# A change to a kernel

A Trainium2 kernel in raw Bass. Each change is traced through the code before it is run; then its result is given, and at the end why.

## The inputs

From the reference program:

~~~python
kernel_name = 'mk_gnn_resnorm_d4_gnn_r8_11df9a'
~~~

The reference program's inputs, by name, type and shape:

~~~text
x: float32 [6250, 64]
src: int32 [206250]
dst: int32 [206250]
edge_attr_64: float32 [206250, 64]
node_vec1: float32 [6250, 1]
node_vec1_n2: float32 [6250, 1]
L0_gnn_ps_w: float32 [1, 64]
L1_gnn_W1_l: float32 [64, 64]
L1_gnn_b1: float32 [64]
L1_gnn_W1_r: float32 [64, 64]
L1_gnn_W2_l: float32 [64, 64]
L1_gnn_b2: float32 [64]
L1_gnn_W2_r: float32 [64, 64]
L2_gnn_W_self: float32 [64, 64]
L2_gnn_b_self: float32 [64]
L2_gnn_W_s2d: float32 [64, 64]
L2_gnn_b_s2d: float32 [64]
L2_gnn_W_d2s: float32 [64, 64]
L2_gnn_b_d2s: float32 [64]
L3_gnn_W1: float32 [64, 256]
L3_gnn_b1: float32 [256]
L3_gnn_W2: float32 [256, 64]
L3_gnn_b2: float32 [64]
L3_gnn_eps: float32 [1]
~~~

## The kernel

This version passes the check below. Parts that the changes do not touch are left out, as marked.

~~~python
from contextlib import ExitStack
import concourse.bass as bass
from concourse import mybir
F32 = mybir.dt.float32
BF16 = mybir.dt.bfloat16
I32 = mybir.dt.int32
F16 = mybir.dt.float16
FP8 = mybir.dt.float8e4
ALU = mybir.AluOpType
ACT = mybir.ActivationFunctionType
AX = mybir.AxisListType.X
P = 128
N, E, D = 6250, 206250, 64
BN = 125
NB = N // BN
WN = 5
WB = BN // WN
WGRP = -(-NB * WB // P)
WT = 2
WE = WT * P
KW = NB * WN
BT = 34
BE = BT * P
TAIL = E - (E // P) * P
# ... lines 25 to 30 stand in the diff
LN_EPS = 1e-5
MOST = 15.0
HW = 3 * D
XW = 2 * D + 1
XP = XW + 1
LOW = 4096.0
PITCH = P
RING = 5
OG = 5
LG = 7
OR = 5
NT = SAMP
DUP = 65536.0
class Count:
    def __init__(self, sem):
        self.sem, self.base, self.n = sem, 0, 0
    def __call__(self, ins, by=1):
        ins.then_inc(self.sem, by)
# ... lines 49 to 51 left out
    def now(self):
# ... lines 53 to 56 left out
        self.base, self.n = self.start + i * per if per else self.start, 0
    def leave(self, trips):
        assert self.n == self.per, (self.n, self.per)
        self.base, self.n = self.start + trips * self.per, 0
def build(nc, x_t, cj_t, ci_t, src, dst, samples, edge_attr, ps_w, w1, b1, w2, b2, w3, w3o, b3s, b3i, b3o,
# ... lines 62 to 71 left out
    at_dram = nc.dram_tensor("at_dram", (NB, P, NB * PITCH // 2), BF16).ap()
    a_dram = nc.dram_tensor("a_dram", (NB, P, NB * PITCH // 2), BF16).ap()
    with ExitStack() as ctx:
        def sb(name, shape, dt, c=ctx):
            return c.enter_context(nc.sbuf_tensor(name, shape, dt))
        def sem(name):
            return ctx.enter_context(nc.semaphore(name))
        iota_key = sb("iota_key", [P, KW], BF16)
        iota_f = sb("iota_f", [P, BN + 3], F32)
        ident_f = sb("ident_f", [P, P], F32)
        ident_b = sb("ident_b", [P, P], BF16)
        thr_i = sb("thr_i", [P, TCOLS], I32)
        thr = sb("thr", [P, TCOLS], F32)
# ... lines 85 to 87 left out
        W1 = sb("W1", [P, D], F32)
        W2 = sb("W2", [P, D], F32)
        W3 = sb("W3", [P, D], F32)
        W3o = sb("W3o", [D, D], F32)
        W4a = sb("W4a", [D, 4 * D], F32)
        W4b = sb("W4b", [P, 2, D], F32)
        bias = sb("bias", [P, 6, D], F32)
        b4 = sb("b4", [P, 2], F32)
        ope = sb("ope", [P, 1], F32)
# ... lines 97 to 103 stand in the diff
        starts = sb("starts", [P, TCOLS], I32)
        bstart = sb("bstart", [P, 1], I32)
        base = sb("base", [P, NB], F32)
        nxt = sb("nxt", [P, TCOLS], F32)
        total = sb("total", [P, 2], F32)
        slow = sb("slow", [1, 1], I32)
# ... lines 110 to 112 left out
        with ExitStack() as early:
            EW = sb("EW", [P, 3, WGRP * WE], F32, early)
        XN = sb("XN", [P, 2, NB, XP], F16)
        with ExitStack() as lay0:
            OHW = sb("OHW", [P, OR * LG, BN], F32, lay0)
        XH = sb("XH", [P, NB, HW], BF16)
        RC = sb("RC", [BN, NB], F32)
        KEYT = sb("KEYT", [P, WT, WGRP * P], F32)
# ... lines 121 to 131 left out
        Z = sb("Z", [BN, RING, D], F32)
        R = sb("R", [BN, D], F32)
        with ExitStack() as pro:
            T1 = sb("T1", [P, WGRP, WE], F32, pro)
            T3 = sb("T3", [P, WGRP, WE], F32, pro)
# ... lines 137 to 143 left out
        pairs = sb("pairs", [P, RING, NB * PITCH // 2], BF16)
        slots = pairs[:, :, :].bitcast(FP8)
        with ExitStack() as lay0:
            KOH = sb("KOH", [P, OR * WT * OG, KW], BF16, lay0)
            LOH = sb("LOH", [P, OR * WT * OG, P], BF16, lay0)
            ea = sb("ea", [P, 2, BT, D], F32, lay0)
            G = sb("G", [P, 2, BT, D], F32, lay0)
# ... lines 151 to 163 left out
        g_idx = sb("g_idx", [P, 3], I32)
# ... lines 165 to 167 left out
        GA = sb("GA", [BN, RING, HW], F32)
        OUTS = sb("OUTS", [BN, NB, D], F32)
        MX = sb("MX", [BN, RING, 2 * D], F32)
        MO = sb("MO", [BN, RING, D], F32)
        AG = sb("AG", [BN, D + 2], F32)
        AL = sb("AL", [BN, RING, D], F32)
        AC = sb("AC", [BN, 2, RING], F32)
        TS = sb("TS", [P, 2, P], F32)
        H1 = sb("H1", [P, 2, BN], F32)
        PS = ctx.enter_context(nc.psum_tensor("PS", [P, 8, 512], F32))
# ... lines 178 to 191 stand in the diff
        order_in, wst_stored, next_in = sem("order_in"), sem("wst_stored"), sem("next_in")
        total_ready = sem("total_ready")
        total_sum = sem("total_sum")
        slow_ready = sem("slow_ready")
        gz = {n: sem("gen_" + n) for n in ("start", "prep", "edge", "step", "index", "dot", "sig", "msg", "sum",
                                           "added", "next", "block_in", "mv", "sd", "x1", "mask")}
# ... lines 198 to 203 stand in the diff
        checked = sem("checked")
        over_kept = sem("over_kept")
        split_ready = sem("split_ready")
        pool_step = sem("pool_step")
# ... lines 208 to 223 left out
        x3_ready = sem("x3_ready")
        slot_in = [sem(f"slot_in{u}") for u in range(RING)]
        slot_used = [sem(f"slot_used{u}") for u in range(RING)]
        agg_taken = sem("agg_taken")
        row_ready = sem("row_ready")
        mt_ready = sem("mt_ready")
        ts_ready = sem("ts_ready")
        h1_ready = sem("h1_ready")
        h1_out = sem("h1_out")
        o_ready = sem("o_ready")
        o_taken = sem("o_taken")
        out_ready = sem("out_ready")
        out_stored = sem("out_stored")
        V = {}
# ... lines 238 to 240 left out
        GR, LR = WB // OG, -(-BT // LG)
# ... lines 242 to 249 left out
        NG = NB // RING
        PREPS = [NG + 1] + [NG + 1] * 5
        F_OF = {0: 0, 1: 1, 3: 2, 4: 3}
        TS0 = {0: 0, 1: NB, 3: 2 * NB, 4: 4 * NB}
# ... lines 254 to 259 left out
        X_NEED = (NB, 2 * NB, 3 * NB, 3 * NB, 4 * NB)
        def settled(e):
            e.sem_inc(settled_waits, 1)
        def need(e, s, v):
            if not isinstance(v, int) or v > 0:
                e.wait_ge(s, v)
        block = ctx.enter_context(nc.Block())
        @block.vector
        def _(e):
            st = Count(dve_step)
            def step(ins, wait=True):
                v = st(ins)
                if wait:
                    e.wait_ge(dve_step, v)
                return v
            def mark(c, ins, by=1):
                v = c(ins, by)
                e.wait_ge(c.sem, v)
            e.wait_ge(iota_done, 2)
            step(e.tensor_copy(iota_key[:, :], iota_i[:, :]), False)
            step(e.tensor_copy(iota_f[:, :], iota_i[:, 0:BN + 3]), False)
# ... lines 281 to 294 stand in the diff
            step(e.tensor_tensor(ytile[:, :, :], XS[:, :, :], cj[:, :].unsqueeze(2).to_broadcast([BN, NB, D]), ALU.mult), False)
            V["y"] = st.now
            e.wait_ge(in_w, 16 * 15)
            step(e.tensor_scalar(W3[0:D, :], W3[0:D, :], 0.5, None, ALU.mult), False)
            step(e.tensor_scalar(W3o[:, :], W3o[:, :], 0.5, None, ALU.mult), False)
            step(e.tensor_scalar(ope[:, :], ope[:, :], 1.0, None, ALU.add), False)
            step(e.tensor_tensor(bias[:, 3, :], bias[:, 3, :], bias[:, 4, :], ALU.add))
            step(e.scalar_tensor_tensor(bias[:, 2, :], bias[:, 3, :], 0.5, bias[:, 2, :], ALU.mult, ALU.add))
            e.wait_ge(low_in, 16 * TCOLS)
            step(e.tensor_copy(low, low_i))
            step(e.tensor_tensor(low, low, thr[:, :].unsqueeze(2).to_broadcast([P, TCOLS, P]), ALU.is_lt))
            step(e.tensor_reduce(below[:, :], low, AX, ALU.add))
            step(e.scalar_tensor_tensor(below[:, :], rowf[:, :], float(P), below[:, :], ALU.mult, ALU.add))
            step(e.tensor_copy(starts[:, :], below[:, :]), False)
            step(e.tensor_scalar(bstart[:, :], below[:, WGRP:TCOLS], float(E - BE), None, ALU.min))
            V["starts"] = st.now
            e.wait_ge(win_in, 16 * 2 * WGRP)
# ... lines 312 to 353 left out
            def normed(to, last=None):
                e.wait_ge(sd_ready, mvr.now)
                step(e.reciprocal(lnrs[:, 0:1], lnsd[:, 0:1]))
                ins = e.tensor_scalar(to, Z[:, 0, :], lnmv[:, 0, 0:1], lnrs[:, 0:1], ALU.subtract, ALU.mult)
# ... lines 358 to 380 left out
            def build_turn(i, first=False):
                for b in range(2):
# ... lines 383 to 389 left out
                    for g in range(GR):
                        n = b * GR + g
                        need(e, win_ready, NBK * (2 * GR * i + n - OR + 1))
                        for w in range(OG):
                            for h in range(WT):
                                t = (n % OR * OG + w) * WT + h
                                W = g * OG + w
                                e.tensor_scalar(KOH[:, t, :], iota_key[:, :], keyc[:, b, h, W:W + 1], None, ALU.is_equal)
                                ins = e.tensor_scalar(LOH[:, t, :], iota_key[:, 0:P], loc[:, b, h, W:W + 1], None, ALU.is_equal)
                        ohr(ins)
# ... lines 400 to 402 left out
                    for g in range(LR):
                        n = b * LR + g
                        need(e, ow_used, 2 * LR * i + n - OR + 1)
                        for q in range(min(LG, BT - g * LG)):
                            t = g * LG + q
                            ins = e.tensor_scalar(OHW[:, (n % OR) * LG + q, :], iota_f[:, 0:BN], dlc[:, b, t:t + 1],
                                                  pac[:, b, t:t + 1], ALU.is_equal, ALU.mult)
                        owr(ins)
                        if g == 1 and not (first and b == 0):
                            rows_stats(j - 1, 1 - b)
            build_turn.grow = (2 * 7, 2, 2, 0, 0, 0, 0, 0, 2, 2 * GR, 2 * LR, 2)
            build_turn(0, True)
            loop(NB // 2 - 1, lambda i: build_turn(i + 1), build_turn.grow)
# ... lines 416 to 422 stand in the diff
            step(e.memset(total[:, 1:2], 1.0))
# ... lines 424 to 429 stand in the diff
            def gstep(ins):
                e.wait_ge(gz["step"], gs(ins))
                settled(e)
            def general_sums(c, swap, count):
                gstep(e.memset(g_msg[:, :], 0.0))
                gstep(e.memset(GA[:, :, :], 0.0))
                e.sem_inc(gz["start"], 1)
                with e.Fori(0, NT) as t:
                    gs.enter(t, 12 if c == 0 else 10)
                    n = NT * c + t + 1
                    e.wait_ge(gz_in[c], 48 * (t + 1))
                    if c == 0:
                        e.wait_ge(gz["edge"], 16 * (t + 1))
                    settled(e)
                    gstep(e.tensor_copy(g_farf[:, :], g_far[:, :]))
                    gstep(e.tensor_copy(g_nearf[:, :], g_near[:, :]))
                    gstep(e.tensor_copy(g_rowf[:, :], g_row[:, :]))
                    gstep(e.tensor_scalar(g_c[:, 0:1], (g_farf if swap else g_nearf)[:, :], N - 0.5, None, ALU.is_lt))
                    gstep(e.tensor_scalar(g_idx[:, 0:1], g_farf[:, :], N - 1.0, None, ALU.min))
                    gstep(e.tensor_scalar(g_idx[:, 1:2], g_nearf[:, :], N - 1.0, None, ALU.min))
                    gstep(e.tensor_scalar(g_same[:, :], g_rowf[:, :], g_nearf[:, 0:1], None, ALU.is_equal))
                    gstep(e.tensor_tensor(g_tmp[:, :], g_same[:, :], g_before[:, :], ALU.mult))
                    gstep(e.tensor_reduce(g_c[:, 1:2], g_tmp[:, :], AX, ALU.add))
                    e.scalar_tensor_tensor(g_idx[:, 2:3], g_c[:, 1:2], DUP, g_nearf[:, :], ALU.mult, ALU.add).then_inc(gz["index"], 1)
                    if c == 0:
                        gstep(e.tensor_tensor(g_edge[:, :], g_edge[:, :], psw[:, :], ALU.mult))
                        e.tensor_reduce(g_c[:, 2:3], g_edge[:, :], AX, ALU.add).then_inc(gz["dot"], 1)
                        e.wait_ge(gz["sig"], t + 1)
                        settled(e)
                        gstep(e.tensor_tensor(g_c[:, 3:4], g_c[:, 2:3], g_c[:, 0:1], ALU.mult))
                    weight = g_c[:, 3:4] if c == 0 else g_c[:, 0:1]
                    if count:
                        gstep(e.tensor_copy(g_msg[:, 2 * D:2 * D + 1], g_c[:, 0:1]))
                    else:
                        gstep(e.memset(g_msg[:, 2 * D:2 * D + 1], 0.0))
                    e.wait_ge(gz_rows[c], 32 * (t + 1))
                    settled(e)
                    e.tensor_scalar(g_msg[:, 0:D], g_got[:, :], weight, None, ALU.mult).then_inc(gz["msg"], 1)
                    e.wait_ge(gz["sum"], n)
                    settled(e)
                    e.tensor_tensor(g_acc[:, :], g_acc[:, :], PS[:, 6, 0:HW], ALU.add).then_inc(gz["added"], 1)
                    e.wait_ge(gz["added"], n)
                    gs.leave(NT)
            with e.If(general > 0):
                general_sums(0, False, False)
                with e.Fori(0, NB) as j:
# ... lines 476 to 486 left out
                    e.sem_inc(gz["x1"], 1)
# ... lines 488 to 510 left out
            def group_in(p, g, odd):
# ... lines 512 to 515 left out
                e.wait_ge(slot_used[RING - 1], NG * p + g + 1)
# ... lines 517 to 523 left out
            def finish(p, j, u, prev):
                n = {0: 0, 1: 1, 3: 2, 4: 5}[p]
                if prev and p != 0:
                    up = (u - 1) % RING
                    e.wait_ge(sd_ready, mvr.now)
                    v = step(e.reciprocal(lnrs[:, up:up + 1], lnsd[:, up:up + 1]), False)
                e.wait_ge(o_ready, NB * F_OF[p] + j + 1)
# ... lines 531 to 534 left out
                if prev:
                    e.wait_ge(dve_step, v)
# ... lines 537 to 544 left out
            for p in range(5):
                def turn(g, gather, fin, odd=0, p=p, first=False):
                    for u in range(RING):
                        if gather and p != 3:
                            e.wait_ge(slot_used[u], NG * p + g + 1)
                            gather_in(p, RING * g + u, u)
                        if fin:
                            finish(p, RING * (g - 1) + u, u, not (first and u == 0))
                    if gather and p == 3:
                        group_in(p, g, odd)
# ... lines 555 to 557 left out
                turn(1, True, p != 2, 1, first=True)
                grow = tuple(RING * n for n in GROW[p]) + (0,) * 4
                if p == 3:
                    grow = tuple(2 * n for n in (grow[0] + GROUP_STEPS,) + grow[1:])
                    def both(i):
                        turn(2 * i + 2, True, True, 0)
                        turn(2 * i + 3, True, True, 1)
                    loop(NG // 2 - 1, both, grow)
                else:
                    loop(NG - 2, lambda i: turn(i + 2, True, p != 2), grow)
                if p != 2:
                    turn(NG, False, True)
                if p in (1, 3, 4):
                    e.wait_ge(sd_ready, mvr.now)
                    step(e.reciprocal(lnrs[:, RING - 1:RING], lnsd[:, RING - 1:RING]))
                    normalise(p, NB - 1, RING - 1)
# ... lines 574 to 579 stand in the diff
            e.memset(lowt[:, :], LOW)
            e.memset(ident_f[:, :], 0.0).then_inc(iota_done, 1)
            e.wait_ge(iota_done, 1)
            e.affine_select(out=ident_f[:, :], in_=ident_f[:, :], compare_op=ALU.not_equal, fill=1.0,
                            base=0, pattern=[[-1, P]], channel_multiplier=1).then_inc(iota_done, 1)
            def gather(to, table, index, axis, s):
                e.indirect_dma_start(out=to, out_offset=None, in_=table,
                                     in_offset=bass.IndirectOffsetOnAxis(ap=index, axis=axis)).then_inc(s, 16)
            e.wait_ge(dve_step, V["rows"])
            for g in range(TCOLS):
                gather(low_i[:, g, :], dst_rows, rowi[:, g:g + 1], 0, low_in)
            e.wait_ge(dve_step, V["starts"])
            for g in range(WGRP):
                gather(WD[:, g, :], dst_flat, starts[:, g:g + 1], 1, win_in)
                gather(WS[:, g, :], src_flat, starts[:, g:g + 1], 1, win_in)
# ... lines 595 to 607 left out
            def general_sums(c):
                e.wait_ge(gz["start"], c + 1)
                e.wait_ge(gz["prep"], 16 * sum(PREPS[:c + 1]))
                e.sem_inc(gz["next"], 1)
                table = y_dram if c == 0 else row_dram
                with e.Fori(0, NT) as t:
                    n = NT * c + t + 1
                    e.wait_ge(gz["index"], n)
                    settled(e)
                    gather(g_got[:, :], table, g_idx[:, 0:1], 0, gz_rows[c])
                    gather(g_acc[:, :], sum_dram, g_idx[:, 1:2], 0, gz_rows[c])
                    e.wait_ge(gz["added"], n)
                    settled(e)
                    e.indirect_dma_start(out=sum_dram, out_offset=bass.IndirectOffsetOnAxis(ap=g_idx[:, 2:3], axis=0),
                                         in_=g_acc[:, :], in_offset=None, bounds_check=N - 1, oob_is_err=False).then_inc(gz_kept[c], 16)
                    e.wait_ge(gz_kept[c], 16 * (t + 1))
                    e.sem_inc(gz["next"], 1)
            with e.If(general > 0):
                e.memset(g_before[:, :], 1.0).then_inc(gz["mask"], 1)
                e.wait_ge(gz["mask"], 1)
                e.affine_select(out=g_before[:, :], in_=g_before[:, :], compare_op=ALU.is_gt, fill=0.0,
                                base=0, pattern=[[-1, P]], channel_multiplier=1).then_inc(gz["mask"], 1)
                e.wait_ge(gz["mask"], 2)
                general_sums(0)
            st, x3r = Count(pool_step), Count(x3_ready)
            for f, p in enumerate((0, 1, 3)):
# ... lines 634 to 637 left out
                with e.Fori(0, NB) as j:
# ... lines 639 to 644 left out
                    def step(ins):
                        e.wait_ge(pool_step, st(ins))
                        settled(e)
                    step(e.tensor_copy(to[:, 0:D], v))
                    step(e.tensor_tensor(RP[:, :], v, to[:, 0:D], ALU.subtract))
                    if p == 0:
                        step(e.tensor_copy(to[:, D:2 * D], RP[:, :]))
                        x3r(e.tensor_tensor(to[:, 2 * D:HW], RP[:, :], to[:, D:2 * D], ALU.subtract))
                    else:
                        x3r(e.tensor_tensor(to[:, D:2 * D], RP[:, :], lowt[:, :], ALU.mult))
                    e.wait_ge(x3_ready, NB * (f + 1) + j + 1)
                    st.leave(NB)
            with e.If(general > 0):
                general_sums(5)
            outv = out.rearrange("(b p) d -> p b d", p=BN)
            with e.Fori(0, NG) as g:
                e.wait_ge(out_ready, RING * (g + 1))
                e.dma_start(outv[:, bass.ds(RING * g, RING), :], OUTS[:, bass.ds(RING * g, RING), :]).then_inc(out_stored, 16)
# ... lines 663 to 669 stand in the diff
            e.dma_start(psw[:, :], ps_w.to_broadcast([P, D])).then_inc(in_w, 16)
            with nc.allow_non_contiguous_dma(reason="a bias as a column"):
                for to, frm in ((W1[:, :], w1), (W2[:, :], w2), (W3[:, :], w3), (W3o[:, :], w3o), (W4a[:, :], w4a),
                                (W4b[:, :, :], w4b.rearrange("(c k) n -> k c n", c=2)),
                                (b4[:, :], b4a.rearrange("(c k) -> k c", c=2))):
                    e.dma_start(to, frm).then_inc(in_w, 16)
            for n, v in enumerate((b1, b2, b3s, b3i, b3o, b4b)):
                e.dma_start(bias[:, n, :], v.rearrange("(a d) -> a d", a=1).to_broadcast([P, D])).then_inc(in_w, 16)
            e.dma_start(ope[:, :], eps.rearrange("(a d) -> a d", a=1).to_broadcast([P, 1])).then_inc(in_w, 16)
            k = E // P
            ordered = bass.AP(tensor=dst.tensor, offset=0, ap=[[k, P], [1, k + 1]])
            e.dma_start(dord[:, :], ordered).then_inc(order_in, 16)
            e.dma_start(dend[:, :], dst[k * P:E].rearrange("(a n) -> a n", a=1)).then_inc(order_in, 16)
            e.wait_ge(dve_step, V["y"])
            e.dma_start(y_dram.rearrange("(b p) d -> p b d", p=BN), ytile[:, :, :]).then_inc(y_stored, 16)
            e.wait_ge(dve_step, V["starts"])
            e.dma_start(bst_dram, bstart[0:NB + 2, :]).then_inc(bst_stored, 16)
            e.wait_ge(bst_stored, 16)
            def load_edges(i, b):
# ... lines 689 to 692 left out
                e.dma_start(srcc[:, b, :], src[bass.ds(first, BE)].rearrange("(p t) -> p t", t=BT)).then_inc(src_in[b], 16)
                need(e, ow_used, LR * (j - 1))
                e.dma_start(dstc[:, b, :], dst[bass.ds(first, BE)].rearrange("(p t) -> p t", t=BT)).then_inc(ed_in[b], 16)
                e.dma_start(ea[:, b, :, :], edge_attr[bass.ds(first, BE), :].rearrange("(p t) d -> p t d", t=BT)).then_inc(ed_in[b], 16)
            def store_turn(i):
                for b in range(2):
# ... lines 699 to 701 left out
                    e.dma_start(at_dram[bass.ds(j, 1), :, :].rearrange("a p n -> (a p) n"), pairs[:, b, :]).then_inc(at_stored[b], 16)
                    e.wait_ge(tr_out, TROUT * (j + 1))
                    e.dma_start(a_dram[bass.ds(j, 1), :, :].rearrange("a p n -> (a p) n"), pairs[:, 2 + b, :]).then_inc(a_stored[b], 16)
            load_edges(0, 0)
            with nc.allow_non_contiguous_dma(reason="starts in the order of the windows"):
                e.dma_start(wst_dram[0:WGRP * P, :].rearrange("(g p) a -> p (g a)", p=P), below[:, 0:WGRP]).then_inc(wst_stored, 16)
                e.dma_start(wst_dram[WGRP * P:WGRP * P + 1, :], below[P - 1:P, WGRP - 1:WGRP]).then_inc(wst_stored, 16)
                e.wait_ge(wst_stored, 32)
                e.dma_start(nxt[:, 0:WGRP], wst_dram[1:WGRP * P + 1, :].rearrange("(g p) a -> p (g a)", p=P)).then_inc(next_in, 16)
                e.dma_start(nxt[0:NB, WGRP:TCOLS], wst_dram[WB:WB * (NB + 1), :].rearrange("(p w) a -> p (w a)", w=WB)[:, 0:1]).then_inc(next_in, 16)
# ... lines 712 to 717 left out
            def load_turn(p, g):
                for u in range(RING):
                    need(e, slot_used[u], g + NG * p)
                    if p == 3:
                        rows = NB // RING
                        w = RING * PITCH // 2
                        to = pairs[:, u, :].rearrange("p (j n) -> p j n", n=w)
                        frm = a_dram[rows * u:rows * (u + 1), :, bass.ds(g * w, w)].rearrange("j p n -> p j n")
                    else:
                        to = pairs[:, u, :]
                        frm = at_dram[bass.ds(RING * g + u, 1), :, :].rearrange("a p n -> (a p) n")
                    e.dma_start(to, frm).then_inc(slot_in[u], 16)
            def general_sums(c, near, far):
                e.wait_ge(gz["start"], c + 1)
                for k in range(NG):
                    e.dma_start(sum_dram[k * RING * BN:(k + 1) * RING * BN, :].rearrange("(b p) d -> p b d", p=BN), GA[:, :, :]).then_inc(gz["prep"], 16)
                if c > 0:
                    rows = HS if c == 2 else XS
                    e.dma_start(row_dram.rearrange("(b p) d -> p b d", p=BN), rows[:, :, :]).then_inc(gz["prep"], 16)
                e.wait_ge(gz["prep"], 16 * sum(PREPS[:c + 1]))
                def edges(t, rows):
                    e.wait_ge(gz["next"], (NT + 1) * c + t + 1)
                    at = bass.ds(t * P, P)
                    e.dma_start(g_far[:, :], far[at].rearrange("(p a) -> p a", a=1)).then_inc(gz_in[c], 16)
                    e.dma_start(g_near[:, :], near[at].rearrange("(p a) -> p a", a=1)).then_inc(gz_in[c], 16)
                    e.dma_start(g_row[:, :], near[at].rearrange("(a p) -> a p", a=1).to_broadcast([P, P])).then_inc(gz_in[c], 16)
                    if c == 0:
                        e.dma_start(g_edge[0:rows, :], edge_attr[bass.ds(t * P, rows), :]).then_inc(gz["edge"], 16)
                with e.Fori(0, NT - 1) as t:
# ... lines 747 to 752 stand in the diff
                e.dma_start(XS[:, :, :], x_t).then_inc(gz["prep"], 16)
                general_sums(0, dst, src)
                e.dma_start(GA[:, 0, :], sum_dram[0:BN, :]).then_inc(gz["block_in"], 16)
                with e.Fori(1, NB) as j:
                    e.wait_ge(gz["x1"], j)
                    e.dma_start(GA[:, 0, :], sum_dram[bass.ds(j * BN, BN), :]).then_inc(gz["block_in"], 16)
                e.wait_ge(gz["x1"], NB)
            for p in range(5):
                with e.If(general > 0):
                    if p > 0:
                        e.wait_ge(x3_ready, X_NEED[p])
                    general_sums(p + 1, *((src, dst) if p == 3 else (dst, src)))
                    def sums_turn(g):
                        for u in range(RING):
                            need(e, slot_used[u], g + NG * p)
                            e.dma_start(GA[:, u, :], sum_dram[bass.ds((RING * g + u) * BN, BN), :]).then_inc(slot_in[u], 16)
                    sums_turn(0)
# ... lines 770 to 776 stand in the diff
        def _(e):
            for n, (a, h, items) in enumerate(batches):
                e.wait_ge(col_ready, n + 1)
                to = (KEYT, LOT)[a][:, h, items[0] * P:(items[-1] + 1) * P]
                e.activation(to, PS[:, n % 2, 0:len(items) * P], ACT.Copy).then_inc(col_out, 1)
            e.wait_ge(col_out, NBAT)
            e.wait_ge(dve_step, V["slots"])
            def windows(j, b):
                need(e, oh_ready, GR * (j - 1))
# ... lines 786 to 841 left out
            for p in (0, 1, 3, 4):
# ... lines 843 to 845 left out
                def out_turn(g, first, p=p, spread=spread):
                    for u in range(RING):
                        j = RING * g + u
                        e.wait_ge(mt_ready, NB * F_OF[p] + j + 1)
                        k = D if p == 4 else P
                        e.activation(TS[0:k, 0, 0:BN], PS[0:k, 6 if p == 3 else 5, 0:BN], ACT.Copy).then_inc(ts_ready, 1)
                        if p == 3:
                            e.activation(TS[0:D, 1, 0:BN], PS[0:D, 6, P:P + BN], ACT.Copy).then_inc(ts_ready, 1)
                        if p == 4:
                            e.wait_ge(h1_ready, j + 1)
                            for c in range(2):
                                e.activation(H1[:, c, :], PS[:, 6, c * P:c * P + BN], ACT.Identity, bias=b4[:, c:c + 1]).then_inc(h1_out, 1)
                        if p != 0 and not (first and u == 0):
                            spread(j - 1, (u - 1) % RING)
                out_turn(0, True)
                with e.Fori(1, NG) as g:
                    out_turn(g, False)
                if p != 0:
# ... lines 864 to 869 stand in the diff
                    e.wait_ge(col_out, n - 1)
                for k, it in enumerate(items):
                    frm = (T3, T1)[a][:, it, h * P:(h + 1) * P]
                    ins = e.transpose(PS[:, n % 2, k * P:(k + 1) * P], frm, ident_f[:, :])
                ins.then_inc(col_ready, 1)
            e.wait_ge(col_out, NBAT)
            def build_turn(i):
                for b in range(2):
                    j = 2 * i + b
                    for g in range(GR):
                        n = b * GR + g
                        e.wait_ge(oh_ready, GR * j + g + 1)
                        for k, ws in enumerate(BANKS):
                            need(e, win_out, WOUT * j + NBK * (g - 1) + k + 1)
                            for q, w in enumerate(ws):
                                for h in range(WT):
                                    t = (n % OR * OG + w) * WT + h
                                    ins = e.matmul(PS[:, k, q * KW:(q + 1) * KW], LOH[:, t, :], KOH[:, t, :], start=h == 0, stop=h == WT - 1)
                            ins.then_inc(win_ready, 1)
                    need(e, h0_taken, j - 1)
                    e.wait_ge(rows_in[b], 16 * BT * (i + 1))
                    for g in range(LR):
                        e.wait_ge(ow_ready, LR * j + g + 1)
                        for q in range(min(LG, BT - g * LG)):
                            t = g * LG + q
                            ins = e.matmul(PS[0:BN, 5 + b, 0:D], OHW[:, ((b * LR + g) % OR) * LG + q, :], G[:, b, t, :],
                                           start=t == 0, stop=t == BT - 1)
                        ins.then_inc(ow_used, 1)
                        e.wait_ge(win_out, WOUT * (j + 1))
                        for n in range(*TSPLIT[g:g + 2]):
                            need(e, tr_out, TROUT * j + n - 1)
                            settled(e)
                            bank = PS[:, 3 + (b * TROUT + n) % 2, :]
                            for k, h in enumerate(range(TB * n, min(TB * n + TB, NB))):
                                ins = e.matmul(bank[:, k * PITCH:(k + 1) * PITCH], slots[:, b, h * PITCH:(h + 1) * PITCH], ident_b[:, :],
                                               start=True, stop=True)
                            ins.then_inc(tr_ready, 1)
            build_turn(0)
            with e.Fori(0, NB // 2 - 1) as i:
                build_turn(i + 1)
            e.wait_ge(total_ready, 1)
            e.matmul(PS[0:1, 7, 0:1], total[:, 0:1], total[:, 1:2], start=True, stop=True).then_inc(total_sum, 1)
            e.wait_ge(slow_ready, 1)
            general = e.value_load(slow[0:1, 0:1], min_val=0, max_val=1)
            def general_sums(c):
                with e.Fori(0, NT) as t:
                    e.wait_ge(gz["msg"], NT * c + t + 1)
# ... lines 917 to 1012 stand in the diff
    from concourse.bass_utils import run_bass_kernel_spmd
    v = {k: np.asarray(a) for k, a in inputs.items()}
    def nodes(a):
        return np.ascontiguousarray(a.reshape(NB, BN, -1).transpose(1, 0, 2))
    def padded(a, fill):
        return np.concatenate([a, np.full(EP - E, fill, a.dtype)])
    arrays = {
        "x_t": nodes(v["x"]),
        "cj_t": nodes(v["node_vec1"])[:, :, 0],
# ... lines 1022 to 1028 stand in the diff
        "b1": v["L1_gnn_b1"],
        "w2": np.concatenate([v["L1_gnn_W2_l"].T, v["L1_gnn_W2_r"].T]),
        "b2": v["L1_gnn_b2"],
        "w3": np.concatenate([v["L2_gnn_W_s2d"], v["L2_gnn_W_self"]]),
# ... lines 1033 to 1042 left out
    arrays = {k: np.ascontiguousarray(a) for k, a in arrays.items()}
    nc = bacc.Bacc("TRN2", target_bir_lowering=False, num_devices=1)
    args = [nc.dram_tensor(k, a.shape, mybir.dt.from_np(a.dtype), kind="ExternalInput").ap() for k, a in arrays.items()]
    args.append(nc.dram_tensor("out", (N, D), F32, kind="ExternalOutput").ap())
    build(nc, *args)
    return run_bass_kernel_spmd(nc, [arrays], core_ids=[0]).results[0]["out"]
~~~

## The check

Each version is built for the chip and then run in the instruction-level simulator with its race detector on. The run must end, and the outputs must be finite and agree with the reference within bounds. A version can fail by a data race, a semaphore race, a deadlock, NaN or inf, wrong values, a read of memory that it has not written, or a refusal by the build. The simulator fills memory that was never written with NaN and refuses most reads of bytes that still belong to an earlier tile. The race detector takes semaphore waits and drains, with what follows from them, as order. Queue order serves between TensorE's matmuls and transposes, except in the row-tile case below; on another engine it does not order a compute instruction's write after an earlier compute instruction's read, whatever the distance. It also counts as data races, when nothing orders them, two engines on one PSUM bank and 32-partition quadrant, reads included; two matmuls from different row tiles of one tiling mode into one bank and quadrant; and two Pool instructions in which different Q7 cores both read or both write the same 16 partitions, the cores being counted from each operand's start partition. A wait on an engine's compute instruction covers its earlier compute instructions. Most reads of SBUF or PSUM bytes last written under another tensor's name are refused, padding included.

## Change 1, to the kernel above

~~~diff
--- before.py
+++ after.py
@@ -25,6 +25,7 @@
 ROWS = 1650
 EP = ROWS * P
 SAMP = -(-E // P)
+SCOLS = -(-SAMP // P)
 TCOLS = WGRP + 1
 FAR = 20000.0
 MAGIC = 12582912.0
@@ -97,7 +98,7 @@
         epsc = sb("epsc", [P, 1], F32)
         most = sb("most", [P, 1], F32)
         lowt = sb("lowt", [BN, D], F32)
-        cnt = sb("cnt", [P, TCOLS], F32)
+        ones_b = sb("ones_b", [P, 1], BF16)
         rowf = sb("rowf", [P, TCOLS], F32)
         rowi = sb("rowi", [P, TCOLS], I32)
         below = sb("below", [P, TCOLS], F32)
@@ -178,14 +179,19 @@
         win_of = [EW[:, k, :].rearrange("p (g e) -> p g e", e=WE) for k in range(3)]
         WDF, WSF, T2 = win_of
         WD, WS = WDF.bitcast(I32), WSF.bitcast(I32)
-        samp_i = T1[:, :, :].rearrange("p g e -> p (g e)")[:, 0:SAMP].bitcast(I32)
-        samp_f = T3[:, :, :].rearrange("p g e -> p (g e)")[:, 0:SAMP]
-        mask = EW[:, 2, 0:SAMP]
+        samp_i = T1[:, 0, 0:SCOLS].bitcast(I32)
+        samp_f = T1[:, 1, 0:SCOLS]
+        every_i = EW[:, 1, 0:TCOLS * P].bitcast(I32)
+        every = EW[:, 2, 0:TCOLS * P]
+        masks = [t[:, :, :, :].rearrange("p b t d -> p (b t d)").bitcast(BF16)[:, k * TCOLS * P:(k + 1) * TCOLS * P]
+                 for t in (ea, G) for k in range(2 * BT * D * 2 // (TCOLS * P))]
+        masks.append(T3[:, :, :].rearrange("p g e -> p (g e)").bitcast(BF16)[:, 0:TCOLS * P])
         low = EW[:, 0, 0:TCOLS * P].rearrange("p (g e) -> p g e", e=P)
         low_i = low.bitcast(I32)
         junk = slots[:, RING - 1, :]
         in_x, in_w, in_samp = sem("in_x"), sem("in_w"), sem("in_samp")
         iota_done = sem("iota_done")
+        counted = sem("counted")
         dve_step = sem("dve_step")
         settled_waits = sem("settled_waits")
         y_stored, bst_stored = sem("y_stored"), sem("bst_stored")
@@ -198,6 +204,7 @@
         gz_in, gz_rows, gz_kept = ([sem(f"gen_{n}{c}") for c in range(6)] for n in ("in", "rows", "kept"))
         low_in, win_in = sem("low_in"), sem("win_in")
         src_in = [sem("src_in0"), sem("src_in1")]
+        ahead_in = sem("ahead_in")
         ed_in = [sem("ed_in0"), sem("ed_in1")]
         dot_ready = sem("dot_ready")
         sig_ready = sem("sig_ready")
@@ -281,14 +288,17 @@
             step(e.tensor_copy(ident_b[:, :], ident_f[:, :]), False)
             step(e.tensor_copy(base[:, :], base_i[:, :]), False)
             step(e.memset(epsc[:, :], LN_EPS), False)
+            step(e.memset(ones_b[:, :], 1.0), False)
+            step(e.tensor_copy(every, every_i), False)
             step(e.memset(most[:, :], -MOST), False)
             step(e.tensor_copy(thr[:, :], thr_i[:, :]))
             e.wait_ge(in_samp, 16)
             step(e.tensor_copy(samp_f, samp_i))
-            for g in range(TCOLS):
-                step(e.tensor_scalar(mask, samp_f, thr[:, g:g + 1], None, ALU.is_lt))
-                step(e.tensor_reduce(cnt[:, g:g + 1], mask, AX, ALU.add))
-            step(e.tensor_scalar(rowf[:, :], cnt[:, :], 1.0, 0.0, ALU.subtract, ALU.max))
+            for c in range(SCOLS):
+                step(e.tensor_scalar(masks[c], every, samp_f[:, c:c + 1], None, ALU.is_gt), False)
+            V["masks"] = st.now
+            e.wait_ge(counted, 1)
+            step(e.tensor_scalar(rowf[:, :], PS[:, 0, 0:TCOLS], 1.0, 0.0, ALU.subtract, ALU.max))
             step(e.tensor_copy(rowi[:, :], rowf[:, :]))
             V["rows"] = st.now
             e.wait_ge(in_x, 48)
@@ -416,7 +426,6 @@
             rows_done(NB - 2)
             rows_stats(NB - 1, 1)
             rows_done(NB - 1)
-            step(e.memset(XH[:, :, :], 0.0))
             e.wait_ge(ed_in[0], 32 * (NB // 2 + 1))
             e.wait_ge(src_in[0], 16 * (NB // 2 + 1))
             e.wait_ge(over_kept, NB)
@@ -424,6 +433,7 @@
             e.tensor_reduce(total[:, 0:1], over[:, :], AX, ALU.add).then_inc(total_ready, 1)
             e.wait_ge(total_sum, 1)
             e.tensor_scalar(slow[:, :], PS[0:1, 7, 0:1], 0.0, None, ALU.is_gt).then_inc(slow_ready, 1)
+            step(e.memset(XH[:, :, :], 0.0))
             e.wait_ge(slow_ready, 1)
             general = e.value_load(slow[0:1, 0:1], min_val=0, max_val=1)
             gs = Count(gz["step"])
@@ -574,6 +584,8 @@
         @block.gpsimd
         def _(e):
             e.iota(iota_i[:, :], pattern=[[1, KW]], base=0, channel_multiplier=0)
+            e.iota(every_i[:, 0:WGRP * P], pattern=[[WN, WGRP * P]], base=0, channel_multiplier=0)
+            e.iota(every_i[:, WGRP * P:TCOLS * P], pattern=[[BN, P]], base=0, channel_multiplier=0)
             e.iota(base_i[:, :], pattern=[[BN, NB]], base=0, channel_multiplier=0)
             e.iota(thr_i[:, 0:WGRP], pattern=[[WN * P, WGRP]], base=0, channel_multiplier=WN)
             e.iota(thr_i[:, WGRP:TCOLS], pattern=[[0, 1]], base=0, channel_multiplier=BN)
@@ -663,7 +675,7 @@
             e.wait_ge(out_stored, 16 * NG)
         @block.sync
         def _(e):
-            e.dma_start(samp_i, samples.rearrange("(a s) -> a s", a=1).to_broadcast([P, SAMP])).then_inc(in_samp, 16)
+            e.dma_start(samp_i, samples).then_inc(in_samp, 16)
             e.dma_start(XS[:, :, :], x_t).then_inc(in_x, 16)
             e.dma_start(cj[:, :], cj_t).then_inc(in_x, 16)
             e.dma_start(ci[:, :], ci_t).then_inc(in_x, 16)
@@ -747,6 +759,8 @@
                     edges(t, P)
                 edges(NT - 1, E - (NT - 1) * P)
                 e.wait_ge(gz["next"], (NT + 1) * (c + 1))
+            for u in range(RING):
+                e.dma_start(pairs[:, u, :], at_dram[u, :, :]).then_inc(ahead_in, 16)
             e.wait_ge(slow_ready, 1)
             general = e.value_load(slow[0:1, 0:1], min_val=0, max_val=1)
             with e.If(general > 0):
@@ -770,7 +784,12 @@
                     with e.Fori(1, NG) as g:
                         sums_turn(g)
                 with e.Else():
-                    load_turn(p, 0)
+                    if p == 0:
+                        e.wait_ge(ahead_in, 16 * RING)
+                        for u in range(RING):
+                            e.sem_inc(slot_in[u], 16)
+                    else:
+                        load_turn(p, 0)
                     with e.Fori(0, NG - 1) as g:
                         load_turn(p, g + 1)
         @block.scalar
@@ -864,6 +883,11 @@
                     spread(NB - 1, RING - 1)
         @block.tensor
         def _(e):
+            e.wait_ge(dve_step, V["masks"])
+            for g in range(TCOLS):
+                for c in range(SCOLS):
+                    ins = e.matmul(PS[:, 0, g:g + 1], masks[c][:, g * P:(g + 1) * P], ones_b[:, :], start=c == 0, stop=c == SCOLS - 1)
+            ins.then_inc(counted, 1)
             e.wait_ge(dve_step, V["keys"])
             for n, (a, h, items) in enumerate(batches):
                 if n >= 2:
@@ -917,96 +941,129 @@
                     e.matmul(PS[:, 6, 0:HW], g_same[:, :], g_msg[:, :], start=True, stop=True).then_inc(gz["sum"], 1)
             with e.If(general > 0):
                 general_sums(0)
-            for p in range(5):
+            def parts(p):
                 x3 = X_IN[p]
                 wide = {0: XW, 1: HW, 2: 2 * D, 3: XW, 4: 2 * D}[p]
-                def turn(g, gather, fin, fast, odd=0, p=p, x3=x3, wide=wide):
+                f = F_OF.get(p)
+                ts = 2 if p == 3 else 1
+                turned = PS[:, 6 if p == 3 else 5, :]
+                def turn_input(g, u):
+                    j = RING * g + u
+                    if p == 1:
+                        e.wait_ge(row_ready, j + 1)
+                    else:
+                        e.wait_ge(agg_taken, NB * p + j + 1)
+                    need(e, ts_ready, TS0[p] + ts * j)
+                    if p == 4:
+                        settled(e)
+                        e.transpose(turned[0:D, 0:BN], MX[:, u, 0:D], ident_f[0:BN, 0:BN]).then_inc(mt_ready, 1)
+                    else:
+                        ins = e.transpose(turned[:, 0:BN], MX[:, u, :], ident_f[0:BN, 0:BN])
+                        if p == 3:
+                            ins = e.transpose(turned[0:D, P:P + BN], MO[:, u, :], ident_f[0:BN, 0:BN])
+                        ins.then_inc(mt_ready, 1)
+                def hidden(g, u):
+                    j = RING * g + u
+                    e.wait_ge(ts_ready, TS0[p] + j + 1)
+                    need(e, h1_out, 2 * j)
+                    for c in range(2):
+                        ins = e.matmul(PS[:, 6, c * P:c * P + BN], W4a[:, c * P:(c + 1) * P], TS[0:D, 0, 0:BN], start=True, stop=True)
+                    ins.then_inc(h1_ready, 1)
+                def output(g, u):
+                    j = RING * g + u
+                    need(e, o_taken, NB * f + j)
+                    o = PS[0:BN, 7, 0:D]
+                    if p == 4:
+                        e.wait_ge(h1_out, 2 * (j + 1))
+                        e.matmul(o, H1[:, 0, :], W4b[:, 0, :], start=True, stop=False)
+                        ins = e.matmul(o, H1[:, 1, :], W4b[:, 1, :], start=False, stop=True)
+                    else:
+                        e.wait_ge(ts_ready, TS0[p] + ts * (j + 1))
+                        W = (W1, W2, None, W3)[p]
+                        ins = e.matmul(o, TS[:, 0, 0:BN], W[:, :], start=True, stop=p != 3)
+                        if p == 3:
+                            ins = e.matmul(o, TS[0:D, 1, 0:BN], W3o[:, :], start=False, stop=True)
+                    ins.then_inc(o_ready, 1)
+                def ready(g, u):
+                    e.wait_ge(slot_in[u], 16 * (NG * p + g + 1))
+                    if p == 3:
+                        if u == 0:
+                            e.wait_ge(agg_taken, NB * p + (-2 if isinstance(g, int) and g == 0 else RING * (g - 1)))
+                    else:
+                        need(e, agg_taken, NB * p + RING * g + u - RING + 1)
+                    settled(e)
+                def products(u, a, b, fast, odd):
                     sums = group_sums(odd) if p == 3 else PS[:, 0:RING, :]
-                    turned = PS[:, 6 if p == 3 else 5, :]
-                    for u in range(RING):
-                        if fin:
-                            f = F_OF[p]
-                            j = RING * (g - 1) + u
-                            ts = 2 if p == 3 else 1
-                            if p == 1:
-                                e.wait_ge(row_ready, j + 1)
-                            else:
-                                e.wait_ge(agg_taken, NB * p + j + 1)
-                            need(e, ts_ready, TS0[p] + ts * j)
-                            if p == 4:
-                                settled(e)
-                                e.transpose(turned[0:D, 0:BN], MX[:, u, 0:D], ident_f[0:BN, 0:BN]).then_inc(mt_ready, 1)
-                            else:
-                                ins = e.transpose(turned[:, 0:BN], MX[:, u, :], ident_f[0:BN, 0:BN])
-                                if p == 3:
-                                    ins = e.transpose(turned[0:D, P:P + BN], MO[:, u, :], ident_f[0:BN, 0:BN])
-                                ins.then_inc(mt_ready, 1)
-                        if gather:
-                            e.wait_ge(slot_in[u], 16 * (NG * p + g + 1))
-                            if p == 3:
-                                if u == 0:
-                                    e.wait_ge(agg_taken, NB * p + (-2 if isinstance(g, int) and g == 0 else RING * (g - 1)))
-                            else:
-                                need(e, agg_taken, NB * p + RING * g + u - RING + 1)
-                            settled(e)
-                        def products(a, b):
-                            if not fast:
-                                if b == NB:
-                                    e.matmul(sums[0:BN, u, 0:wide], ident_f[0:BN, 0:BN], GA[:, u, 0:wide], start=True, stop=True).then_inc(slot_used[u], 1)
-                                return
-                            for n in range(a, b):
-                                if p == 3:
-                                    k, q = n // RING, n % RING
-                                    m = e.matmul(sums[:, q, 0:wide], slots[:, u, n * PITCH:(n + 1) * PITCH], x3[:, u * (NB // RING) + k, 0:wide],
-                                                 start=u == 0 and k == 0 and q % 2 == 0,
-                                                 stop=u == RING - 1 and k == NB // RING - 1 and (q % 2 == 1 or q == RING - 1))
-                                else:
-                                    m = e.matmul(sums[:, u, 0:wide], slots[:, u, n * PITCH:(n + 1) * PITCH], x3[:, n, 0:wide],
-                                                 start=n == 0, stop=n == NB - 1)
-                            if b == NB:
-                                m.then_inc(slot_used[u], 1)
-                        if gather:
-                            products(0, NB // 2)
-                        if fin and p == 4:
-                            e.wait_ge(ts_ready, TS0[p] + j + 1)
-                            need(e, h1_out, 2 * j)
-                            for c in range(2):
-                                ins = e.matmul(PS[:, 6, c * P:c * P + BN], W4a[:, c * P:(c + 1) * P], TS[0:D, 0, 0:BN], start=True, stop=True)
-                            ins.then_inc(h1_ready, 1)
-                        if gather:
-                            products(NB // 2, NB)
-                        if fin:
-                            need(e, o_taken, NB * f + j)
-                            o = PS[0:BN, 7, 0:D]
-                            if p == 4:
-                                e.wait_ge(h1_out, 2 * (j + 1))
-                                e.matmul(o, H1[:, 0, :], W4b[:, 0, :], start=True, stop=False)
-                                ins = e.matmul(o, H1[:, 1, :], W4b[:, 1, :], start=False, stop=True)
-                            else:
-                                e.wait_ge(ts_ready, TS0[p] + ts * (j + 1))
-                                W = (W1, W2, None, W3)[p]
-                                ins = e.matmul(o, TS[:, 0, 0:BN], W[:, :], start=True, stop=p != 3)
-                                if p == 3:
-                                    ins = e.matmul(o, TS[0:D, 1, 0:BN], W3o[:, :], start=False, stop=True)
-                            ins.then_inc(o_ready, 1)
+                    if not fast:
+                        if b == NB:
+                            e.matmul(sums[0:BN, u, 0:wide], ident_f[0:BN, 0:BN], GA[:, u, 0:wide], start=True, stop=True).then_inc(slot_used[u], 1)
+                        return
+                    for n in range(a, b):
+                        if p == 3:
+                            k, q = n // RING, n % RING
+                            last = u == RING - 1 and k == NB // RING - 1
+                            m = e.matmul(sums[:, q, 0:wide], slots[:, u, n * PITCH:(n + 1) * PITCH], x3[:, u * (NB // RING) + k, 0:wide],
+                                         start=u == 0 and k == 0 and q % 2 == 0, stop=last and (q % 2 == 1 or q == RING - 1))
+                        else:
+                            m = e.matmul(sums[:, u, 0:wide], slots[:, u, n * PITCH:(n + 1) * PITCH], x3[:, n, 0:wide],
+                                         start=n == 0, stop=n == NB - 1)
+                    if b == NB:
+                        m.then_inc(slot_used[u], 1)
+                return turn_input, hidden, output, ready, products
+            def turn(p, g, gather, fin, fast, odd=0):
+                turn_input, hidden, output, ready, products = parts(p)
+                for u in range(RING):
+                    if fin:
+                        turn_input(g - 1, u)
+                    if gather:
+                        ready(g, u)
+                        products(u, 0, NB // 2, fast, odd)
+                    if fin and p == 4:
+                        hidden(g - 1, u)
+                    if gather:
+                        products(u, NB // 2, NB, fast, odd)
+                    if fin:
+                        output(g - 1, u)
+            def change(p):
+                EARLY = NB - RING - 1
+                turn_input, _, output, _, _ = parts(p - 1)
+                _, _, _, ready, products = parts(p)
+                for u in range(RING):
+                    turn_input(NG - 1, u)
+                    ready(0, u)
+                    for a, b in ((0, NB // 2), (NB // 2, EARLY)):
+                        if u == 0:
+                            e.wait_ge(x3_ready, X_NEED[p] - NB + b)
+                        products(u, a, b, True, 0)
+                    output(NG - 1, u)
                 e.wait_ge(x3_ready, X_NEED[p])
-                def turns(fast, p=p, turn=turn):
-                    turn(0, True, False, fast)
-                    turn(1, True, p != 2, fast, 1)
-                    if p == 3:
-                        with e.Fori(0, NG // 2 - 1) as i:
-                            turn(2 * i + 2, True, True, fast, 0)
-                            turn(2 * i + 3, True, True, fast, 1)
-                    else:
-                        with e.Fori(0, NG - 2) as i:
-                            turn(i + 2, True, p != 2, fast)
-                    if p != 2:
-                        turn(NG, False, True, fast)
+                for u in range(RING):
+                    products(u, EARLY, NB, True, 0)
+            def turns(p, fast):
+                after_output = p in (1, 2, 4)
+                if fast and after_output:
+                    change(p)
+                else:
+                    if after_output:
+                        turn(p - 1, NG, False, True, fast)
+                    e.wait_ge(x3_ready, X_NEED[p])
+                    if not fast:
+                        general_sums(p + 1)
+                    turn(p, 0, True, False, fast)
+                turn(p, 1, True, p != 2, fast, 1)
+                if p == 3:
+                    with e.Fori(0, NG // 2 - 1) as i:
+                        turn(p, 2 * i + 2, True, True, fast, 0)
+                        turn(p, 2 * i + 3, True, True, fast, 1)
+                else:
+                    with e.Fori(0, NG - 2) as i:
+                        turn(p, i + 2, True, p != 2, fast)
+            for p in range(5):
                 with e.If(general > 0):
-                    general_sums(p + 1)
-                    turns(False)
+                    turns(p, False)
                 with e.Else():
-                    turns(True)
+                    turns(p, True)
+            turn(4, NG, False, True, True)
 def kernel(**inputs):
     import concourse.bacc as bacc
     import numpy as np
@@ -1022,7 +1079,7 @@
         "ci_t": nodes(v["node_vec1_n2"])[:, :, 0],
         "src_p": padded(v["src"], 0),
         "dst_p": padded(v["dst"], 2 * N),
-        "samples": v["dst"][::P],
+        "samples": np.concatenate([v["dst"][::P], np.full(SCOLS * P - SAMP, P * BN, v["dst"].dtype)]).reshape(P, SCOLS),
         "edge_attr": v["edge_attr_64"],
         "ps_w": v["L0_gnn_ps_w"],
         "w1": np.concatenate([v["L1_gnn_W1_l"].T, v["L1_gnn_W1_r"].T]),
~~~

### Trace

1. Hunks in order.
 - `SCOLS` added.
 - `cnt` replaced by `ones_b`.
 - `samp_i`, `samp_f`, `every_i`, `every` and `masks` are new views over T1, EW, ea, G and T3; sems `counted` and `ahead_in` are new.
 - DVE: 13 mask compares, a wait on `counted`, and `rowf` from PS bank 0.
 - DVE: the `XH` memset moves behind `slow_ready`.
 - Pool: two iotas into `every_i`.
 - Sync: a [P, SCOLS] sample load, five loads of `pairs` ahead of `slow_ready`, and `sem_inc(slot_in[u], 16)` for p = 0.
 - Tensor: counting matmuls, then turns regrouped with `change(p)`.
 - Host: `samples` padded and reshaped.

2. Sizes. SAMP = 1612, SCOLS = 13 and 13*128 = 1664, so 52 pads. TCOLS*P = 1408. Each of ea and G holds 2*34*64*2 = 8704 bf16, and 8704 // 1408 = 6 masks; 12 plus the one in T3 (5120 bf16) makes 13 = SCOLS. `every` takes 1408 of EW's 2560 columns.

3. Values. `thr[p,g]` = 640g + 5p, and the first iota gives 5n at n = 128g + p, which is the same. The last column is 125p in both. `every > samp` equals `samp < thr`. Pads are 16000, above the largest threshold 125*127 = 15875, so they never count. Ones in bf16 summed in fp32 up to 1612 are exact. lhsT [128 samples, 128 thresholds] times ones [128,1] gives a column over p, as `cnt[:, g]` was.

4. Does `start` of column g+1 destroy column g in bank 0? The Trainium skill's PSUM page says a starting matmul clears written-bits over the bank, not data. Column g is finished by then, so it survives. K = 128, bf16 on both operands and one output column are legal.

5. Order of the counting. Pool's `every_i` iotas precede `ident_f`'s memset, and DVE waits `iota_done` 2. The `every` copy is unwaited, but the `thr` copy two lines later waits and covers it, with `ones_b`. `samp_f` is waited. Tensor waits `V["masks"]`; DVE waits `counted`, which sits on the last matmul. Bank 0 is next written after `V["keys"]`, later than the `rowf` read. T1, T3 and EW are rewritten by DVE after `counted`, hence after the masks completed. WS gathers and the ea and G loads follow `V["starts"]`, which is behind `counted`. All are written and read under their own names. Whether a prologue tensor lies under ea or G cannot be seen: pairs (32000 B), KOH (25000) and LOH (12800) put ea about 69800 B past T1, and T1 with T3 take 20480.

6. `XH` memset later. XH shares bytes with OHW (lay0 is closed before XH), and OHW's last matmuls are already behind `rows_done(NB - 1)`; later is only safer. Can Pool's f = 0 writes come before the zeroing now that `slow_ready` no longer covers it? Pool converts results of pass 0. Those need `turn_input`, which waits `agg_taken` from DVE's gather, behind the waited memset. Tensor reads XH after `x3_ready` from Pool. Ordered by data flow, though Pool's own wait lines are left out.

7. Early load of `pairs`. The `at_dram` source: no wait on `at_stored` appears between `load_turn` and its use in the old code, so the final store waits stand in lines 712 to 717, ahead of this point. Slots 0 to 3 as destinations: the stores that read them are then complete, and `tr_out` of the last block covers the transposing matmuls and the writes into 2+b. Slot 4 is `junk`, formerly protected by `slow_ready` through DVE's `over_kept` wait. Does anything still order the junk writer? `most` = -15 as a [P,1] column suggests the check is an activation on ScalarE; if it precedes that block's transpose evacuation there, the `tr_out` wait covers it. The writer's lines (786 to 841) are left out, so this remains the weakest point.

8. `slot_in` for p = 0. Five DMAs give 80 on `ahead_in`, and sync waits 16*5 = 80, then adds 16 to each. Tensor's wait is 16*(0+0+1) = 16. Only after slot_used reaches 1 is the next load issued, giving 32. No wait can be met by a mixture of increments, and the full sum means all five have landed.

9. Tensor outside `change`. `turn` keeps the order turn_input, ready, half, hidden, half, output, with g-1 passed in: blocks 5(g-1)+u as before. The final output turn of passes 0, 1 and 3 moves into passes 1, 2 and 4; pass 4's is emitted after the loop. Pass 2 has no output and pass 3 takes the plain path. Nothing is lost or doubled.

10. `change(p)`: can the early waits starve? EARLY = 50-5-1 = 44. At u = 0 the wait asks for blocks 0 to 24, then 0 to 43, of the new input. Outputs 0 to 44 have been issued by turn 9. DVE normalises block j inside the finish of j+1, and finish 44 has `o_ready` 45 blocks in; so 43 can be normalised. ScalarE does `spread(43)` at block 44, whose `mt_ready` was issued. Pool then raises `x3_ready` for 44 blocks. EARLY = 45 would need output 45; 44 does not. The remaining outputs 45 to 49 are all issued in the loop before the full wait, so DVE can finish 49 and normalise it. No cycle.

11. Accumulation and banks in `change`. Five groups stay open in banks 0 to 4, one bank each, so no start clears another's bits. Outputs go to bank 7; transposes to bank 5, or 6 when p-1 = 3. For p = 4, `ready` asks `agg_taken` 196 to 200 exactly as the old first turn did, so the sums of pass 3 are guarded the same way. `slot_used` rises only at b = NB, after the last products; DVE's next gather into MX[u] therefore follows `turn_input` of the old block. Blocks 44 to 49 being written by Pool are disjoint from those read early.

12. General branch: `general_sums(p + 1)` now follows the old pass's outputs and the x3 wait, as before.

13. Space: `ones_b` is 2 bytes where `cnt` was 44; no growth.

14. Forecast. No printed line shows a fault: counts, banks, early waits and semaphores agree. The riskiest new access is the load into `pairs[:, 4, :]` before `slow_ready`, against the `junk` writer; for slot 4 the closing order lies in left-out lines. A pass is expected, with a data race as the main alternative.

Verdict before the run: it passes the check (chance of passing: 66 in 100).

### Result

The version passed the check.

## Why change 1 passed

A near version deadlocked:

~~~text
DeadlockException: Deadlock detected!
simulate(): machine quiescent with 43 timeline(s) still parked — deadlock:
  core 0 I-10182: parked on SemWait { wait: SyncWait { sync_type: semaphore, id: 181, ant_name: Some("x3_ready"), wait_mode: sem_ge_imm, wait_value: Some(145), wait_reg: None }, receive_overhead_ns: 29 }
  core 0 I-101
~~~

From that version to this one:

~~~diff
--- before.py
+++ after.py
@@ -1026,4 +1026,5 @@
                         output(g - 1, u)
             def change(p):
+                EARLY = NB - RING - 1
                 turn_input, _, output, _, _ = parts(p - 1)
                 _, _, _, ready, products = parts(p)
@@ -1031,5 +1032,5 @@
                     turn_input(NG - 1, u)
                     ready(0, u)
-                    for a, b in ((0, NB // 2), (NB // 2, NB - RING)):
+                    for a, b in ((0, NB // 2), (NB // 2, EARLY)):
                         if u == 0:
                             e.wait_ge(x3_ready, X_NEED[p] - NB + b)
@@ -1038,5 +1039,5 @@
                 e.wait_ge(x3_ready, X_NEED[p])
                 for u in range(RING):
-                    products(u, NB - RING, NB, True, 0)
+                    products(u, EARLY, NB, True, 0)
             def turns(p, fast):
                 after_output = p in (1, 2, 4)
~~~

`change(p)` runs the new pass's products while the old pass still owes its last five outputs, so an early wait can ask for input rows that TensorE itself must unlock. Turns 1 to 9 of the old pass issued outputs for blocks 0 to 44. Before the first `output(NG - 1, u)`, at `u == 0`, TensorE waits for `X_NEED[p] - NB + b`. In passes other than 0, `finish` completes the previous block (`if prev and p != 0`), so a row for block j needs `o_ready` of block j+1, and only then can Pool raise `x3_ready`. With 45 outputs issued, rows 0 to 43 can become ready: 44 of them.

`EARLY = NB - RING - 1` is 44, so the wait asks for exactly those. The near version used `NB - RING` = 45. For p = 2 that is 150 - 50 + 45 = 145, the parked `x3_ready` value in the message. Row 44 needed output 45, which TensorE issues after that wait: a cycle. The rule comes from the code, and the message confirms its number. The held-back products follow the full `e.wait_ge(x3_ready, X_NEED[p])`, by which time outputs 45 to 49 are all issued, and they start at `EARLY`, so no product is skipped.

On a chip. No chip run of this version is shown, and a pass in the simulator leaves that open.

The trace in hindsight. The forecast was right. Step 10 decided it, and it named the near version's cycle: "EARLY = 45 would need output 45". It is too broad in one place: "DVE normalises block j inside the finish of j+1" is guarded by `p != 0`. In `change(1)`, after pass 0, there is no such lag, so 45 would ask for 95, which outputs 0 to 44 can supply; the near run parked later, at 145, the value for p = 2.

Steps 5, 6 and 7 leaned on left-out lines: allocations, Pool's waits, and the ScalarE `junk` writer, for which step 7 guessed from `most`. The pass settles these for the simulator: no race or refused read was reported for the masks, the later `XH` memset or the early load into `pairs`.

To carry over. When a pass starts consuming rows before its predecessor's last outputs are issued, count the outputs already issued, subtract the total lag of the stages between (here one block, and none after pass 0; the lags of DVE and ScalarE fall on the same block and do not add), and compare that with the largest count the early wait demands.
